# Causal masking of the score-maximum pieces moved from TensorE mask matmuls to VectorE, with the constants and their semaphore counts reworked

A Trainium2 kernel in raw Bass, reviewed for correctness before it was run.

## The reference

~~~python
import numpy as np
import jax
import jax.numpy as jnp
def _softmax(x, axis=-1):
    return jax.nn.softmax(x, axis=axis)
def _gelu(x):
    return jax.nn.gelu(x, approximate=True)
def _silu(x):
    return jax.nn.silu(x)
def _sigmoid(x):
    return jax.nn.sigmoid(x)
def _layernorm(x, axis=-1, eps=1e-05):
    m = jnp.mean(x, axis=axis, keepdims=True)
    v = jnp.var(x, axis=axis, keepdims=True)
    return (x - m) / jnp.sqrt(v + eps)
def _scatter_add(tgt, idx, src, axis=0):
    return tgt.at[idx].add(src)
def _segment_sum(src, seg, n):
    return jax.ops.segment_sum(src, seg, n)
kernel_name = 'mk_prb_d1_jaxref_r4_a417ac'
def setup_inputs(seed: int=0):
    np.random.seed(seed)
    _w = jnp.asarray
    def _L0_attn_setup():
        import jax, jax.numpy as jnp
        import numpy as np
        D_MODEL = 256
        N_HEAD = 16
        HEAD_DIM = D_MODEL // N_HEAD
        key = jax.random.key(seed)
        k1, k2, k3 = jax.random.split(key, 3)
        x = jax.random.normal(k1, (2, 512, D_MODEL), dtype=jnp.float32)
        w_in = jax.random.normal(k2, (3 * D_MODEL, D_MODEL), dtype=jnp.float32) * (1.0 / np.sqrt(D_MODEL))
        w_out = jax.random.normal(k3, (D_MODEL, D_MODEL), dtype=jnp.float32) * (1.0 / np.sqrt(D_MODEL))
        return {'x': x, 'w_in': w_in, 'w_out': w_out}
    _L0_attn_in = _L0_attn_setup()
    def _L0_ffn_setup():
        import jax, jax.numpy as jnp
        import numpy as np
        DIM = 256
        def _reference_tuple_inner(x, W_r, W_k, W_v, mu_r, mu_k):
            B, T, C = x.shape
            x_prev = jnp.concatenate([jnp.zeros((B, 1, C), x.dtype), x[:, :-1, :]], axis=1)
            xr = mu_r * x + (1.0 - mu_r) * x_prev
            xk = mu_k * x + (1.0 - mu_k) * x_prev
            r = jax.nn.sigmoid(jnp.einsum('btc,dc->btd', xr, W_r))
            k = jnp.einsum('btc,dc->btd', xk, W_k)
            k_act = jnp.square(jax.nn.relu(k))
            out = r * jnp.einsum('btc,dc->btd', k_act, W_v)
            new_state = x[:, -1, :]
            return (out, new_state)
        key = jax.random.key(seed)
        ks = jax.random.split(key, 6)
        B, T, C = (8, 512, DIM)
        x = jax.random.normal(ks[0], (B, T, C), dtype=jnp.float32)
        s = 1.0 / np.sqrt(C)
        W_r = jax.random.uniform(ks[1], (C, C), jnp.float32, -s, s)
        W_k = jax.random.uniform(ks[2], (C, C), jnp.float32, -s, s)
        W_v = jax.random.uniform(ks[3], (C, C), jnp.float32, -s, s)
        mu_r = jax.random.uniform(ks[4], (C,), jnp.float32)
        mu_k = jax.random.uniform(ks[5], (C,), jnp.float32)
        return {'x': x, 'W_r': W_r, 'W_k': W_k, 'W_v': W_v, 'mu_r': mu_r, 'mu_k': mu_k}
    _L0_ffn_in = _L0_ffn_setup()
    _d = {'L0_attn_x': _L0_attn_in['x'], 'L0_attn_w_in': _L0_attn_in['w_in'], 'L0_attn_w_out': _L0_attn_in['w_out'], 'L0_ffn_W_r': _L0_ffn_in['W_r'], 'L0_ffn_W_k': _L0_ffn_in['W_k'], 'L0_ffn_W_v': _L0_ffn_in['W_v'], 'L0_ffn_mu_r': _L0_ffn_in['mu_r'], 'L0_ffn_mu_k': _L0_ffn_in['mu_k']}
    _x0 = _d['L0_attn_x']
    _d['L0_attn_x'] = jax.random.normal(jax.random.fold_in(jax.random.key(seed), 1), (2, 2048, 256), dtype=_x0.dtype)
    del _x0
    return _d
def reference(L0_attn_x, L0_attn_w_in, L0_attn_w_out, L0_ffn_W_r, L0_ffn_W_k, L0_ffn_W_v, L0_ffn_mu_r, L0_ffn_mu_k):
    def _L0_attn_ref(x, w_in, w_out):
        import jax, jax.numpy as jnp
        import numpy as np
        D_MODEL = 256
        N_HEAD = 16
        HEAD_DIM = D_MODEL // N_HEAD
        B, T, D = x.shape
        qkv = jnp.einsum('btd,ed->bte', x, w_in)
        q, k, v = jnp.split(qkv, 3, axis=2)
        def heads(t):
            return t.reshape(B, T, N_HEAD, HEAD_DIM).transpose(0, 2, 1, 3)
        q, k, v = (heads(q), heads(k), heads(v))
        att = jnp.einsum('bhqd,bhkd->bhqk', q, k) / np.sqrt(HEAD_DIM).astype(np.float32)
        causal = jnp.tril(jnp.ones((T, T), dtype=bool))
        att = jnp.where(causal, att, 0.0)
        att = jax.nn.softmax(att, axis=-1)
        out = jnp.einsum('bhqk,bhkd->bhqd', att, v)
        out = out.transpose(0, 2, 1, 3).reshape(B, T, D)
        return jnp.einsum('btd,ed->bte', out, w_out)
    def _L0_ffn_ref(x, W_r, W_k, W_v, mu_r, mu_k):
        import jax, jax.numpy as jnp
        import numpy as np
        DIM = 256
        def _reference_tuple_inner(x, W_r, W_k, W_v, mu_r, mu_k):
            B, T, C = x.shape
            x_prev = jnp.concatenate([jnp.zeros((B, 1, C), x.dtype), x[:, :-1, :]], axis=1)
            xr = mu_r * x + (1.0 - mu_r) * x_prev
            xk = mu_k * x + (1.0 - mu_k) * x_prev
            r = jax.nn.sigmoid(jnp.einsum('btc,dc->btd', xr, W_r))
            k = jnp.einsum('btc,dc->btd', xk, W_k)
            k_act = jnp.square(jax.nn.relu(k))
            out = r * jnp.einsum('btc,dc->btd', k_act, W_v)
            new_state = x[:, -1, :]
            return (out, new_state)
        return _reference_tuple_inner(x, W_r, W_k, W_v, mu_r, mu_k)[0]
    x = L0_attn_x
    xn = _layernorm(x, axis=-1)
    x = x + _L0_attn_ref(xn, L0_attn_w_in, L0_attn_w_out) + _L0_ffn_ref(xn, L0_ffn_W_r, L0_ffn_W_k, L0_ffn_W_v, L0_ffn_mu_r, L0_ffn_mu_k)
    return x
_drawn_inputs = setup_inputs
def setup_inputs(seed=0):
    import zlib
    import numpy as np
    out = dict(_drawn_inputs(seed))
    spreads = {}
    factors = {'L0_ffn_W_r': 3.308, 'L0_ffn_mu_r': 6.652}
    for name, (base, spread) in spreads.items():
        noise = np.random.default_rng([zlib.crc32(name.encode()), seed]).standard_normal(out[name].shape)
        drawn = base * np.exp(spread * noise) if base else spread * noise
        out[name] = jnp.asarray(drawn.astype(out[name].dtype))
    for name, factor in factors.items():
        out[name] = (out[name] * factor).astype(out[name].dtype)
    return out
~~~

## The kernel before

This version passed the check below.

Parts that the change does not touch are left out, as marked.

~~~python
from contextlib import ExitStack
import concourse.bass as bass
from concourse import mybir
F32 = mybir.dt.float32
BF16 = mybir.dt.bfloat16
F32R = mybir.dt.float32r
ALU = mybir.AluOpType
ACT = mybir.ActivationFunctionType
AX_X = mybir.AxisListType.X
P = 128
B, T, C = 2, 2048, 256
H, HD = 16, 16
SCALE = 0.25
EPS = 1e-5
CC = C // P
CH = 512
NCH = T // CH
SUB = CH // P
NT = T // P
GH = 4
NG = H // GH
HW = 32
NEG = -1e30
LOWEST = -3e38
Q_PARTS = (0, 1, 0)
K_PARTS = (0, 0, 1)
ROWS = HD * len(Q_PARTS)
SHIFT_PARTS = 2
KROWS = ROWS + SHIFT_PARTS
HALF = 64
HEAD_AT = (0, 2, 1, 3)
PIECE0 = [SUB * (GH // 2) * u * (u + 1) // 2 for u in range(NCH + 1)]
PIECES = PIECE0[NCH]
AHEAD_FROM = 17
HALVES = 2
TOKEN_STEPS = 12
PIECES_FROM = TOKEN_STEPS + 8
PIECES_UNTIL = B * NCH * TOKEN_STEPS - 2
WEIGHT_AT = {(3, 3): 0, (3, 10): 1, (1, 2): 2, (2, 8): 3}
SV_AT = {(3, 2): 0, (3, 4): 1, (3, 7): 2, (3, 9): 3}
FIRST_SV_AT = {(0, 0): 0, (0, 1): 1, (0, 2): 2, (0, 3): 3}
MAX_STEPS = 4
NORM_STEPS = 4
LAG = 2
NORM_AT = GH * LAG + 1
KT0 = [SUB * u * (u + 1) // 2 for u in range(NCH + 1)]
KTILES = KT0[NCH]
SLOTS = KTILES * GH
OUT_AT = {**{(2, 8 + k): k for k in range(4)}, **{(3, k): 4 + k for k in range(16)}}
OUTS = B * NT
DIAGS = 8
OUT_CHUNKS = len(OUT_AT) // SUB
ORING = 4
PRING = 16
SRING = 3
MRING = 2
MBANKS = 2 * MRING
def piece(f):
    u = max(v for v in range(NCH) if PIECE0[v] <= f)
    js, pc = divmod(f - PIECE0[u], u + 1)
    j, s = divmod(js, SUB)
    return u, j, s, pc, (CH if pc < u else P * (s + 1))
def key_tiles(u):
    return SUB * (u + 1)
def first_query(u, kt):
    return P * max(0, kt - SUB * u)
def spread_pieces():
    halves = [(u, kt, half) for u in range(NCH) for kt in range(key_tiles(u)) for half in range(HALVES)]
    return {halves[(AHEAD_FROM * HALVES + f) % PIECES]: [f] for f in range(PIECES)}
SPREAD = spread_pieces()
HEAD_START = sum(len(SPREAD[u, kt, half]) for u, kt, half in SPREAD if KT0[u] + kt >= AHEAD_FROM)
def pieces_at(u, kt, half):
    return SPREAD[u, kt, half], KT0[u] + kt >= AHEAD_FROM
def score_uses(first, last):
    uses = []
    for u in range(NCH):
        for kt in range(key_tiles(u)):
# ... lines 78 to 82 left out
            uses += [("scores", (KT0[u] + kt) * GH + at) for at in range(GH // 2, GH)]
    return uses
def bank_of(what, which, G):
    first, last = G == 0, G == B * NG - 1
    before = sum(len(score_uses(g == 0, False)) for g in range(G))
    return (before + score_uses(first, last).index((what, which))) % SRING
def rows_of(h, rows):
    return slice(h // 2 * HALF, h // 2 * HALF + rows)
def pieces_beside_tokens(n, step):
    def until(at):
        return HEAD_START * min(max(0, at - PIECES_FROM), PIECES_UNTIL - PIECES_FROM) // (PIECES_UNTIL - PIECES_FROM)
    return range(until(n * TOKEN_STEPS + step), until(n * TOKEN_STEPS + step + 1))
def build(nc, x, w_in_t, w_r_t, w_k_t, w_v_t, w_out_t, mu_rk, out):
    parts_d = nc.dram_tensor("parts_d", [2, 2 * B, C, T], F32, kind="Internal").ap()
    vpad_d = nc.dram_tensor("vpad_d", [B * NG, P, NT, GH * HW], F32, kind="Internal").ap()
    ffn_d = nc.dram_tensor("ffn_d", [B * T, C], F32, kind="Internal").ap()
    with ExitStack() as whole:
        ident = whole.enter_context(nc.sbuf_tensor("ident", [P, P], F32))
        w_out_sb = whole.enter_context(nc.sbuf_tensor("w_out_sb", [P, CC, C], F32))
        consts_ready = whole.enter_context(nc.semaphore("consts_ready"))
# ... lines 103 to 107 left out
        with ExitStack() as ctx:
            attn_t = ctx.enter_context(nc.sbuf_tensor("attn_t", [P, B * CC, T], F32))
            stage_attention(nc, block, ops, stores, ident, attn_t, ffn_d, w_out_sb, out)
class Stores:
    CREDIT = 16
    PARTS = 2 * 2 * 16
    FREE = 2
    def __init__(self, nc, ctx):
        def sem(name):
            return ctx.enter_context(nc.semaphore(name))
# ... lines 118 to 120 left out
        self.gated_ready = sem("gated_ready")
    def parts_and_values(self, engine):
        for i in range(2):
            engine.wait_ge(self.parts_stored[i], self.CREDIT + NCH * self.PARTS)
            engine.wait_ge(self.v_stored[i], self.CREDIT + NCH * SUB * 16)
    def ffn(self, engine):
        for i in range(2):
            engine.wait_ge(self.ffn_stored[i], self.CREDIT + NCH * 16)
    def gates(self, engine):
        engine.wait_ge(self.gated_ready, self.FREE + B * NCH * 2)
class Operands:
    def __init__(self, nc, ctx, parts_d, vpad_d):
        def sb(name, shape, dt=F32):
            return ctx.enter_context(nc.sbuf_tensor(name, shape, dt))
        def sem(name):
            return ctx.enter_context(nc.semaphore(name))
        self.LOADS = len(Q_PARTS) * 2 * 16
        self.q_op = sb("q_op", [P, 2, GH // 2, T], F32R)
        self.k_op = sb("k_op", [P, 2, GH // 2, T], F32R)
        self.v_sb = sb("v_sb", [P, 2, NT, GH * HW])
        self.after = sb("after", [P, NT, GH, HD])
        self.v_after = sb("v_after", [P, 2, NT, GH * HW])
        self.keys_after = sb("keys_after", [P, P])
        self.ones = sb("ones", [P, P])
        self.mask16 = sb("mask16", [P, 2, P], BF16)
        self.pick16 = sb("pick16", [P, 2, P], BF16)
        self.part_max = sb("part_max", [P, NCH, GH * SUB, NCH + 1])
        self.row_max = sb("row_max", [P, NCH, GH, SUB])
        self.shift = sb("shift", [P, NCH, SUB, SHIFT_PARTS, GH])
        self.shift_t = sb("shift_t", [P, 2, HW])
        self.consts_set, self.consts_made = sem("consts_set"), sem("consts_made")
        self.q_loaded = [sem("q_loaded0"), sem("q_loaded1")]
        self.k_loaded = [sem("k_loaded0"), sem("k_loaded1")]
        self.v_loaded = [sem("v_loaded0"), sem("v_loaded1")]
        self.piece_ready, self.piece_reduced = sem("piece_ready"), sem("piece_reduced")
        self.max_ready = sem("max_ready")
        self.hi_ready, self.shift_ready = sem("shift_hi_ready"), sem("shift_ready")
        self.after_ready = sem("after_ready")
        self.ones_placed = sem("ones_placed")
        self.chunk_loaded = [sem(f"chunk_loaded{c}") for c in range(NCH)]
        self.shift_t_ready, self.shift_stored = sem("shift_t_ready"), sem("shift_stored")
        self.shift_loaded = [sem("shift_loaded0"), sem("shift_loaded1")]
        self.SHIFTS = SHIFT_PARTS * 2 * 16
        self.shift_d = nc.dram_tensor("shift_d", [2, SHIFT_PARTS, 2, GH // 2, CH], F32, kind="Internal").ap()
        self.parts_in = parts_d.rearrange("r (z b) (cc g e j d) t -> r z (b cc) g e d j t", b=B, cc=CC, g=2, e=2, j=GH // 2)
        self.v_in = vpad_d.rearrange("(i g) p t f -> i g p t f", g=2)
    def set_constants(self, pool):
        pool.memset(self.ones[:], 1.0).then_inc(self.consts_set, 1)
        pool.memset(self.mask16[:], 0.0).then_inc(self.consts_set, 1)
        pool.memset(self.pick16[:], 0.0).then_inc(self.consts_set, 1)
        pool.memset(self.part_max[:], 0.0).then_inc(self.consts_set, 1)
        pool.memset(self.after[:, NT - 1], 0.0).then_inc(self.consts_set, 1)
        pool.wait_ge(self.consts_set, 5)
        pool.affine_select(out=self.keys_after[:], in_=self.ones[:], compare_op=ALU.is_gt, fill=0.0, base=0,
                           pattern=[[-1, P]], channel_multiplier=1).then_inc(self.consts_made, 1)
        for e in range(2):
            rows = slice(e * HALF, (e + 1) * HALF)
            for half in range(2):
                pool.wait_ge(self.consts_made, 1 + 4 * e + 2 * half)
                mask, pick = self.mask16[rows, half], self.pick16[rows, half]
                pool.affine_select(out=mask, in_=mask, compare_op=ALU.is_ge, fill=NEG, base=half * HALF,
                                   pattern=[[-1, P]], channel_multiplier=1).then_inc(self.consts_made, 1)
                pool.wait_ge(self.consts_made, 2 + 4 * e + 2 * half)
                pool.affine_select(out=pick, in_=pick, compare_op=ALU.not_equal, fill=1.0, base=half * HALF,
                                   pattern=[[-1, P]], channel_multiplier=1).then_inc(self.consts_made, 1)
        pool.wait_ge(self.consts_made, 9)
        floor = self.part_max[:, NCH - 1].rearrange("p (h s) c -> p h s c", s=SUB)[:, :, SUB - 1, NCH]
        pool.affine_select(out=floor, in_=floor, compare_op=ALU.not_equal, fill=LOWEST,
                           base=-(P - 1), pattern=[[0, GH]], channel_multiplier=1).then_inc(self.consts_made, 1)
        for half in range(2):
            counts = self.v_after[:, half].rearrange("p t (h w) -> p t h w", w=HW)[:, :, :, HD:HW]
            pool.iota(counts, pattern=[[-P, NT], [0, GH], [0, HW - HD]], base=T - 1, channel_multiplier=-1,
                      allow_small_or_imprecise_dtypes=True).then_inc(self.consts_made, 1)
    def place_ones(self, sp):
        sp.wait_ge(self.consts_set, 5)
        for e in range(2):
            rows = self.k_op[e * HALF + ROWS:e * HALF + KROWS].rearrange("r p j (n w) -> r (p j n) w", w=P).bitcast(F32)
            sp.dma_start(rows, self.ones[0:SHIFT_PARTS].unsqueeze(1).broadcast_to([SHIFT_PARTS, GH * NT, P])).then_inc(self.ones_placed, 16)
    def load_scores(self, sp, i, p):
        for r in range(len(Q_PARTS)):
            for e in range(2):
                rows = slice(e * HALF + r * HD, e * HALF + (r + 1) * HD)
                sp.dma_start(self.q_op[rows, p].bitcast(F32),
                             self.parts_in[Q_PARTS[r], 0, i, p, e]).then_inc(self.q_loaded[p], 16)
                sp.dma_start(self.k_op[rows, p].bitcast(F32),
                             self.parts_in[K_PARTS[r], 1, i, p, e]).then_inc(self.k_loaded[p], 16)
    def load_chunk(self, sp, c):
        cols = slice(c * CH, (c + 1) * CH)
        for r in range(len(Q_PARTS)):
            for e in range(2):
                rows = slice(e * HALF + r * HD, e * HALF + (r + 1) * HD)
                sp.dma_start(self.q_op[rows, 0, :, cols].bitcast(F32),
                             self.parts_in[Q_PARTS[r], 0, 0, 0, e][:, :, cols]).then_inc(self.chunk_loaded[c], 16)
                sp.dma_start(self.k_op[rows, 0, :, cols].bitcast(F32),
                             self.parts_in[K_PARTS[r], 1, 0, 0, e][:, :, cols]).then_inc(self.chunk_loaded[c], 16)
    def loaded(self, p, groups):
        return (groups - (p == 0)) * self.LOADS
    def place_shift(self, sp, p, u, n):
        sp.wait_ge(self.shift_t_ready, n + 1)
        sp.wait_ge(self.shift_loaded[u % 2], (n // 2 + 1) * self.SHIFTS)
        by_block = self.shift_d[u % 2].rearrange("r e j (s b w) -> b s (r e j) w", s=SUB, w=HW)
        for b in range(P // HW):
            sp.dma_start(by_block[b], self.shift_t[b * HW:(b + 1) * HW, u % 2]).then_inc(self.shift_stored, 16)
        sp.wait_ge(self.shift_stored, (n + 1) * (P // HW) * 16)
        for part in range(SHIFT_PARTS):
            for e in range(2):
                row = e * HALF + ROWS + part
                sp.dma_start(self.q_op[row:row + 1, p, :, u * CH:(u + 1) * CH].bitcast(F32),
                             self.shift_d[u % 2, part, e].unsqueeze(0)).then_inc(self.shift_loaded[u % 2], 16)
    def load_values(self, sp, i, p):
        sp.dma_start(self.v_sb[:, p], self.v_in[i, p]).then_inc(self.v_loaded[p], 16)
    def add_up_after(self, pool, p, n, loads):
        pool.wait_ge(self.v_loaded[p], 16 * loads)
        values = self.v_sb[:, p].rearrange("p t (h w) -> p t h w", w=HW)
        for j in range(NT - 2, -1, -1):
            if j < NT - 2:
                pool.wait_ge(self.after_ready, n * (NT - 1) + NT - 2 - j)
            pool.tensor_tensor(self.after[:, j], self.after[:, j + 1], values[:, j + 1, :, 0:HD], ALU.add).then_inc(self.after_ready, 1)
    def score_piece(self, pe, ps_m, ring, f, p, base):
        u, j, s, pc, width = piece(f)
        pe.wait_ge(self.piece_reduced, base + f + 1 + MRING - ring)
        q0 = u * CH + s * P
        for e in (1, 0):
            rows = slice(e * HALF, e * HALF + ROWS)
            last = pe.matmul(ps_m[:, f % ring * 2 + e, 0:width], self.q_op[rows, p, j, q0:q0 + P],
                             self.k_op[rows, p, j, pc * CH:pc * CH + width], start=True, stop=(pc < u))
        if pc == u:
            for k in range(2):
                for e in (1, 0):
                    half = slice(e * HALF, (e + 1) * HALF)
                    last = pe.matmul(ps_m[:, f % ring * 2 + e, s * P + k * HALF:width], self.pick16[half, k],
                                     self.mask16[half, k, k * HALF:P], start=False, stop=(k == 1))
        last.then_inc(self.piece_ready, 1)
    def reduce_piece(self, dve, ps_m, ring, f, base):
        u, j, s, pc, width = piece(f)
        dve.wait_ge(self.piece_ready, base + f + 1)
        bank = f % ring * 2
        both = self.part_max[:, u].rearrange("p (e j s) c -> p e j s c", j=GH // 2, s=SUB)[:, :, j, s, pc]
        dve.tensor_reduce(both, ps_m[:, bank:bank + 2, 0:width], AX_X, ALU.max).then_inc(self.piece_reduced, 1)
    def max_step(self, dve, k, u, n, reduced):
        by_head = [self.shift[:, u, :, part].rearrange("p s h -> p h s") for part in range(SHIFT_PARTS)]
        if k == 0:
            dve.wait_ge(self.piece_reduced, reduced + MRING)
            dve.tensor_reduce(self.row_max[:, u].rearrange("p h s -> p (h s)"), self.part_max[:, u, :, 0:u + 2], AX_X,
                              ALU.max).then_inc(self.max_ready, 1)
        if k == 1:
            dve.wait_ge(self.max_ready, n + 1)
            dve.tensor_scalar(by_head[0].bitcast(F32R), self.row_max[:, u], -1.0, None, ALU.mult).then_inc(self.hi_ready, 1)
        if k == 2:
            dve.wait_ge(self.hi_ready, n + 1)
            dve.scalar_tensor_tensor(by_head[1], self.row_max[:, u], -1.0, by_head[0], ALU.mult,
                                     ALU.subtract).then_inc(self.shift_ready, 1)
        if k == 3:
            dve.wait_ge(self.shift_ready, n + 1)
            if n >= 2:
                dve.wait_ge(self.shift_stored, (n - 1) * (P // HW) * 16)
            dve.transpose(self.shift_t[:, u % 2], self.shift[:, u].rearrange("p s r h -> p (s r h)")).then_inc(self.shift_t_ready, 1)
    def after_piece(self, dve, f, n0, base, close):
        for u in range(NCH):
            k = f + 1 - PIECE0[u + 1]
            if k == 0 and close:
                for step in range(MAX_STEPS):
                    self.max_step(dve, step, u, n0 + u, base + PIECE0[u + 1])
            elif 0 <= k < MAX_STEPS and not (u == NCH - 1 or close):
                self.max_step(dve, k, u, n0 + u, base + PIECE0[u + 1])
def stage_tokens(nc, block, x, w_in_t, w_r_t, w_k_t, w_v_t, w_out_t, mu_rk,
                 parts_d, vpad_d, ffn_d, ident, w_out_sb, consts_ready, ops, stores):
    with ExitStack() as ctx:
        def sb(name, shape, dt=F32):
            return ctx.enter_context(nc.sbuf_tensor(name, shape, dt))
        def ps(name, shape):
            return ctx.enter_context(nc.psum_tensor(name, shape, F32))
        def sem(name):
            return ctx.enter_context(nc.semaphore(name))
# ... lines 295 to 318 left out
        ps_vr = ps("ps_vr", [P, 2, 2, C])
        ps_m = ps("ps_pieces", [P, 2, CH])
        w_in_loaded, weights_loaded, mu_loaded = sem("w_in_loaded"), sem("weights_loaded"), sem("mu_loaded")
        x_loaded = [sem("x_loaded0"), sem("x_loaded1")]
# ... lines 323 to 337 left out
        CREDIT, PARTS_STORED, FREE = stores.CREDIT, stores.PARTS, stores.FREE
        @block.sync
        def _(sp):
# ... lines 341 to 388 left out
            sp.sem_inc(gated_ready, FREE)
            sp.sem_inc(ops.piece_reduced, MRING)
            for half in range(2):
                sp.sem_inc(ops.shift_loaded[half], ops.SHIFTS)
# ... lines 393 to 395 left out
        def _(pool):
            def batch(b, last):
                for c in range(NCH):
# ... lines 399 to 404 left out
                    for half in range(2):
                        tiles = slice(half * 2, half * 2 + 2)
                        pool.wait_ge(gated_ready, FREE + n * 2 + half + 1)
                        pool.tensor_tensor(ffn[:, par, tiles], ffn[:, par, tiles], x_in[:, par, tiles],
                                           ALU.add).then_inc(ffn_ready, 1)
            pool.memset(ident[:], 0.0).then_inc(setup_done, 1)
            pool.memset(zeros[:], 0.0).then_inc(setup_done, 1)
            pool.wait_ge(setup_done, 2)
            pool.affine_select(out=ident[:], in_=ident[:], compare_op=ALU.not_equal, fill=1.0, base=0,
                               pattern=[[-1, P]], channel_multiplier=1).then_inc(consts_ready, 1)
            pool.memset(v_pad[:, :, :, :, HD:HW], 1.0).then_inc(setup_done, 1)
            ops.set_constants(pool)
            for b in range(B):
                batch(b, b == B - 1)
        def token_stats(dve, n, par, loads):
# ... lines 420 to 426 left out
            dve.wait_ge(aggr_ready, n * SUB + SUB)
            dve.tensor_scalar(var_eps[:], mean_var[:, :, 1], EPS, None, ALU.add).then_inc(var_ready, 1)
        def normalise_tokens(dve, n, par):
            dve.wait_ge(root_ready, n + 1)
# ... lines 431 to 435 left out
            dve.wait_ge(newton, n * 4 + 3)
            dve.tensor_scalar(fix[:], fix[:], -0.5, 1.5, ALU.mult, ALU.add).then_inc(newton, 1)
            dve.wait_ge(newton, n * 4 + 4)
            dve.tensor_tensor(rstd[:], inv_root[:], fix[:], ALU.mult).then_inc(rstd_ready, 1)
# ... lines 440 to 444 left out
        def _(dve):
# ... lines 446 to 449 left out
            def mix_tokens(n, z):
                for cc in range(CC):
                    dve.wait_ge(prev_ready, n * 4 + 2 * (1 - z) + cc + 1)
                    dve.scalar_tensor_tensor(mixed[:, z, cc], xn_t[:, cc, 1:CH + 1], mu[:, z, cc:cc + 1],
                                             mixed[:, z, cc], ALU.mult, ALU.add).then_inc(mixed_ready, 1)
            def low_part(n, par, j):
                dve.wait_ge(hi_ready, n * 4 + j + 1)
                dve.scalar_tensor_tensor(parts[:, par, 1, j], ps_qk[:, j % 2], SCALE if j < CC else 1.0,
                                         parts[:, par, 0, j], ALU.mult, ALU.subtract).then_inc(parts_ready, 1)
            def gate_half(n, par, half):
# ... lines 460 to 463 left out
            def batch(b, last):
                def pieces(c, step):
                    for f in pieces_beside_tokens(b * NCH + c, step):
                        ops.reduce_piece(dve, ps_m, 1, f, 0)
                        ops.after_piece(dve, f, 0, 0, False)
                for c in range(NCH):
                    par = c % 2
# ... lines 471 to 500 left out
            dve.wait_ge(mu_loaded, 16)
            dve.tensor_scalar(one_less_mu[:], mu[:], -1.0, 1.0, ALU.mult, ALU.add).then_inc(mu_ready, 1)
            dve.wait_ge(mu_ready, 1)
            for b in range(B):
                batch(b, b == B - 1)
        @block.scalar
        def _(act):
# ... lines 508 to 510 left out
            def keep_tokens(n, first):
                act.wait_ge(xt_ready, n + 1)
                act.copy(xn_t[:, :, 0:1], zeros[:] if first else xn_t[:, :, CH:CH + 1]).then_inc(halo_ready, 1)
                act.wait_ge(halo_ready, n + 1)
                act.copy(xn_t[:, :, 1:CH + 1], ps_xt[:]).then_inc(xn_t_ready, 1)
            def high_part(n, par, j):
                act.wait_ge(qk_ready, n * 4 + j + 1)
                act.activation(parts[:, par, 0, j].bitcast(F32R), ps_qk[:, j % 2], ACT.Copy,
                               scale=SCALE if j < CC else 1.0).then_inc(hi_ready, 1)
            def keep_v(n, par, half):
                act.wait_ge(v_ready, n * 2 + half + 1)
# ... lines 522 to 547 left out
            act.wait_ge(setup_done, 3)
            keep_tokens(0, True)
            for b in range(B):
                batch(b, b == B - 1)
        @block.tensor
        def _(pe):
# ... lines 554 to 559 left out
                        last = pe.transpose(ps_xt[:, cc, s * P:(s + 1) * P], xn[:, s, cc * P:(cc + 1) * P], ident[:])
                last.then_inc(xt_ready, 1)
            def project_qk(n, j):
                if j >= 2:
                    pe.wait_ge(parts_ready, n * 4 + j - 1)
                else:
                    pe.wait_ge(gated_ready, n * 2 + j + 1)
                for cc in range(CC):
                    last = pe.matmul(ps_qk[:, j % 2], w_in_sb[:, cc, j * P:(j + 1) * P],
                                     xn_t[:, cc, 1:CH + 1], start=(cc == 0), stop=(cc == CC - 1))
                last.then_inc(qk_ready, 1)
            def two_tiles(psum, half, lhs, weights):
                for s in range(2):
                    for cc in range(CC):
                        t = half * 2 + s
                        last = pe.matmul(psum[:, s], lhs[:, cc, t * P:(t + 1) * P], weights[:, cc],
                                         start=(cc == 0), stop=(cc == CC - 1))
                return last
            def batch(b, last_batch):
                def pieces(c, step):
                    at = (b * NCH + c, step)
                    some = pieces_beside_tokens(*at)
                    for f in some:
                        if f == 0:
                            pe.wait_ge(ops.consts_made, 10)
                        if f in PIECE0:
                            pe.wait_ge(ops.chunk_loaded[PIECE0.index(f)], 2 * ops.LOADS)
                        ops.score_piece(pe, ps_m, 1, f, 0, 0)
                for c in range(NCH):
                    n = b * NCH + c
                    pe.wait_ge(xn_t_ready, n + 1)
                    for j in range(2):
                        project_qk(n, j)
                        pieces(c, j)
                    for half in range(2):
                        pe.wait_ge(gate_ready, n * 2 + half + 1)
                        two_tiles(ps_vr[:, half], half, xn_t[:, :, 1:CH + 1], w_in_sb[:, :, 2 * C:3 * C]).then_inc(v_ready, 1)
                        pieces(c, 2 + half)
                    for j in range(2, 4):
                        project_qk(n, j)
                        pieces(c, 2 + j)
                    pe.wait_ge(weights_loaded, 16 * 4)
                    pe.wait_ge(mixed_ready, n * 4 + 2)
                    for m in range(CC):
                        for cc in range(CC):
                            last = pe.matmul(ps_xt[:, m], w_k_sb[:, cc, m * P:(m + 1) * P], mixed[:, 1, cc],
                                             start=(cc == 0), stop=(cc == CC - 1))
                        if m == CC - 1:
                            last.then_inc(kt_ready, 1)
# ... lines 609 to 627 left out
def stage_attention(nc, block, ops, stores, ident, attn_t, ffn_d, w_out_sb, out):
    with ExitStack() as ctx:
        def sb(name, shape, dt=F32):
            return ctx.enter_context(nc.sbuf_tensor(name, shape, dt))
        def ps(name, shape):
            return ctx.enter_context(nc.psum_tensor(name, shape, F32))
        def sem(name):
            return ctx.enter_context(nc.semaphore(name))
# ... lines 636 to 642 left out
        ps_s = ps("ps_s", [P, SRING, CH])
        ps_m = ps("ps_m", [P, MBANKS, CH])
        ps_o = ps("ps_o", [P, CH])
        weight_ready, diag_ready = sem("weight_ready"), sem("diag_ready")
# ... lines 647 to 659 left out
        STORES = GH * 16
        USED = PRING // GH
        q_op, k_op, v_sb, after, v_after = ops.q_op, ops.k_op, ops.v_sb, ops.after, ops.v_after
        keys_after, ones, row_max, shift_loaded, SHIFTS = ops.keys_after, ops.ones, ops.row_max, ops.shift_loaded, ops.SHIFTS
        q_loaded, k_loaded, after_ready, max_ready, shift_ready = (
# ... lines 665 to 667 left out
        def unit_of(i, p, u):
            return (i * 2 + p) * NCH + u
        def weighed_to(n):
            return n // NCH * KTILES + KT0[n % NCH] + USED
        @block.sync
        def _(sp):
# ... lines 674 to 679 left out
            def store_chunk(n):
                sp.wait_ge(total_ready, SUB * (n + 1))
                sp.dma_start(out_tiles[n], total[n % ORING]).then_inc(out_stored[n % ORING], 16)
            def group(i, p, first=False, last=False):
                if not first:
                    keep_normed(i - 1 + p, 1 - p, NCH - 1)
# ... lines 686 to 714 left out
            for half in range(2):
                sp.sem_inc(normed_stored[half], STORES)
            group(0, 0, first=True)
            for i in range(B * CC - 1):
                group(i, 1)
                group(i + 1, 0)
            group(B * CC - 1, 1, last=True)
            for s in normed_stored:
                sp.wait_ge(s, STORES * (1 + B * NG * NCH // 2))
# ... lines 724 to 726 left out
        def _(pool):
            def spread_weight(u, n):
# ... lines 729 to 731 left out
                for d in range(DIAGS):
                    some = slice(d * GH * SUB // DIAGS, (d + 1) * GH * SUB // DIAGS)
                    pool.tensor_tensor(diag_weight[:, u % 2, some], ident[:].unsqueeze(1).broadcast_to([P, GH * SUB // DIAGS, P]),
                                       masked_weight[:, u, some].unsqueeze(2).broadcast_to([P, GH * SUB // DIAGS, P]),
# ... lines 736 to 740 left out
            def group(i, p, first=False, last=False):
                G = i * 2 + p
                for u in range(NCH):
# ... lines 744 to 756 left out
                    for kt in range(SUB * u, SUB * u + SUB):
                        for h in range(GH):
# ... lines 759 to 761 left out
                            blk = probs[:, slot % PRING, 0:P]
                            pool.affine_select(out=blk, in_=blk, compare_op=ALU.is_ge, fill=0.0, base=0,
                                               pattern=[[1, P]], channel_multiplier=-1).then_inc(probs_masked, 1)
                    if last and u == NCH - 1:
                        load_chunk(B * NCH - 1)
# ... lines 767 to 770 left out
            stores.ffn(pool)
            group(0, 0, first=True)
            for i in range(B * CC - 1):
                group(i, 1)
                group(i + 1, 0)
            group(B * CC - 1, 1, last=True)
        @block.scalar
        def _(act):
            def weight(n, u):
                act.wait_ge(max_ready, n + 1)
                act.activation(masked_weight[:, u], row_max[:, u].rearrange("p h s -> p (h s)"), ACT.Exp,
                               scale=-1.0).then_inc(weight_ready, 1)
            def keep_suffix(p, quad, n, bank):
                act.wait_ge(suffix_ready, n + 1)
                act.copy(v_after[:, p, quad * SUB:(quad + 1) * SUB].rearrange("p s (h w) -> p (s h) w", w=HW)[:, :, 0:HD],
                         ps_s[:, bank, 0:SUB * GH * HD].rearrange("p (f d) -> p f d", d=HD)).then_inc(v_after_ready, 1)
            def keep_sums(n, par):
                act.wait_ge(masked_done, n + 2)
# ... lines 789 to 791 left out
            def group(i, p, first=False, last=False):
                G = i * 2 + p
                for u in range(NCH):
                    nxt = NCH if u == NCH - 1 else 0
                    for kt in range(key_tiles(u)):
                        width = CH - first_query(u, kt)
                        act.wait_ge(probs_used, G * KTILES + KT0[u] + kt + 1)
                        for h in range(GH):
                            slot = (KT0[u] + kt) * GH + h
                            act.wait_ge(scores_ready, G * SLOTS + slot + 1)
                            act.activation(probs[:, slot % PRING, 0:width],
                                           ps_s[:, bank_of("scores", slot, i * 2 + p), 0:width], ACT.Exp).then_inc(probs_ready, 1)
                            if h != GH // 2 - 1:
                                continue
# ... lines 806 to 818 left out
            for u in range(2):
                weight(u, u)
            group(0, 0, first=True)
            for i in range(B * CC - 1):
                group(i, 1)
                group(i + 1, 0)
            group(B * CC - 1, 1, last=True)
        @block.vector
        def _(dve):
# ... lines 828 to 846 left out
            def add_tile(k):
                n, t = divmod(k, SUB)
                dve.wait_ge(ffn_loaded[n % ORING], 16 * (n // ORING + 1))
                dve.wait_ge(y_ready, k + 1)
                dve.tensor_tensor(total[n % ORING][:, t], total[n % ORING][:, t], ps_m[:, k % MBANKS, 0:C],
                                  ALU.add).then_inc(total_ready, 1)
            def group(i, p, first=False, last=False):
                G = i * 2 + p
                for u in range(NCH):
                    for hs in range(key_tiles(u) * GH):
                        some, ahead = pieces_at(u, hs // GH, hs % GH // 2)
                        if hs % 2 == 0 and not (ahead and last):
                            base = (G + ahead) * PIECES
                            for f in some:
                                ops.reduce_piece(dve, ps_m, MRING, f, base)
                                ops.after_piece(dve, f, unit_of(i, p, NCH * ahead), base, f + 1 == PIECES)
                        for back, since in ((1, hs), (2, hs + key_tiles(u - 1) * GH)):
                            k, between = divmod(since - NORM_AT, GH)
# ... lines 865 to 868 left out
                if last:
                    for k in range(NORM_STEPS):
                        norm_step(k, unit_of(i, p, NCH - 1), 1, G * (NCH // 2) + (NCH - 1) // 2)
                    for k in range(len(OUT_AT), OUTS):
                        add_tile(k)
            group(0, 0, first=True)
            for i in range(B * CC - 1):
                group(i, 1)
                group(i + 1, 0)
            group(B * CC - 1, 1, last=True)
        @block.tensor
        def _(pe):
            def wait_for_bank(what, which, i, p, first, last):
                uses = score_uses(first, last)
                G = i * 2 + p
# ... lines 884 to 889 left out
                elif uses[at][0] == "own suffix":
                    pe.wait_ge(v_after_ready, uses[at][1] + 1)
                else:
                    pe.wait_ge(v_after_ready, (G + 1) * 4 + uses[at][1] + 1)
            def sum_suffix(p, quad, n, bank):
                pe.wait_ge(after_ready, (n + 1) * (NT - 1))
                tiles = slice(quad * SUB, (quad + 1) * SUB)
# ... lines 897 to 899 left out
                pe.matmul(ps_s[:, bank, 0:width], ones[:], after[:, tiles].rearrange("p s h d -> p (s h d)"),
                          start=False, stop=True).then_inc(suffix_ready, 1)
            def score_tile(u, kt, at, i, p, first, last):
                slot = (KT0[u] + kt) * GH + at
# ... lines 904 to 907 left out
                pe.matmul(ps_s[:, bank_of("scores", slot, i * 2 + p), 0:CH - q0], k_op[rows, p, h % 2, kt * P:(kt + 1) * P],
                          q_op[rows, p, h % 2, u * CH + q0:(u + 1) * CH], start=True, stop=True).then_inc(scores_ready, 1)
            def weigh_values(p, u, kt, G):
                n = G * NCH + u
# ... lines 912 to 934 left out
            def output_tile(k):
                n, t = divmod(k, SUB)
                b, c = divmod(n, NCH)
                if k < MBANKS:
                    pe.wait_ge(ops.piece_reduced, B * NG * PIECES + MRING)
                else:
                    pe.wait_ge(total_ready, k + 1 - MBANKS)
# ... lines 942 to 946 left out
            def between_scores(i, p, u, kt, first, last):
                G = i * 2 + p
# ... lines 949 to 961 left out
            def group(i, p, first=False, last=False):
                G = i * 2 + p
# ... lines 964 to 995 left out
            for c in range(NCH):
                pe.wait_ge(ops.chunk_loaded[c], 2 * ops.LOADS)
            pe.wait_ge(ops.piece_reduced, HEAD_START + MRING)
            stores.gates(pe)
            group(0, 0, first=True)
# ... lines 1001 to 1004 left out
def kernel(L0_attn_x, L0_attn_w_in, L0_attn_w_out, L0_ffn_W_r, L0_ffn_W_k, L0_ffn_W_v, L0_ffn_mu_r, L0_ffn_mu_k):
    import numpy as np
    import concourse.bacc as bacc
    from concourse.bass_utils import run_bass_kernel_spmd
    def laid(a, turn=False):
        a = np.asarray(a)
        return np.ascontiguousarray(a.T if turn else a)
# ... lines 1012 to 1022 left out
    args = [nc.dram_tensor(name, a.shape, F32, kind="ExternalInput").ap() for name, a in inputs.items()]
    y = nc.dram_tensor("y", (B * T, C), F32, kind="ExternalOutput").ap()
# ... lines 1025 to 1028 left out
~~~

## The change

The pass that finds each query row's maximum score used to add the causal mask in PSUM with four small bf16 matmuls per diagonal piece. The new version drops those matmuls and the two bf16 constants. VectorE instead reduces the unmasked columns directly, then runs a fused add-and-max of the diagonal 128x128 block against one fp32 mask for each of the two heads. The fused op's maximum goes to the spare column `pc + 1` of `part_max` with a starting value of 0.0, so the floor for masked scores is kept.

~~~diff
--- before.py
+++ after.py
@@ -141,11 +141,11 @@
         self.after = sb("after", [P, NT, GH, HD])
         self.v_after = sb("v_after", [P, 2, NT, GH * HW])
         self.keys_after = sb("keys_after", [P, P])
         self.ones = sb("ones", [P, P])
-        self.mask16 = sb("mask16", [P, 2, P], BF16)
-        self.pick16 = sb("pick16", [P, 2, P], BF16)
+        self.mask = sb("mask", [P, P])
         self.part_max = sb("part_max", [P, NCH, GH * SUB, NCH + 1])
+        self.masked = sb("masked", [P, 2, P])
         self.row_max = sb("row_max", [P, NCH, GH, SUB])
         self.shift = sb("shift", [P, NCH, SUB, SHIFT_PARTS, GH])
         self.shift_t = sb("shift_t", [P, 2, HW])
         self.consts_set, self.consts_made = sem("consts_set"), sem("consts_made")
@@ -165,35 +165,26 @@
         self.parts_in = parts_d.rearrange("r (z b) (cc g e j d) t -> r z (b cc) g e d j t", b=B, cc=CC, g=2, e=2, j=GH // 2)
         self.v_in = vpad_d.rearrange("(i g) p t f -> i g p t f", g=2)
     def set_constants(self, pool):
         pool.memset(self.ones[:], 1.0).then_inc(self.consts_set, 1)
-        pool.memset(self.mask16[:], 0.0).then_inc(self.consts_set, 1)
-        pool.memset(self.pick16[:], 0.0).then_inc(self.consts_set, 1)
+        pool.memset(self.mask[:], 0.0).then_inc(self.consts_set, 1)
         pool.memset(self.part_max[:], 0.0).then_inc(self.consts_set, 1)
         pool.memset(self.after[:, NT - 1], 0.0).then_inc(self.consts_set, 1)
-        pool.wait_ge(self.consts_set, 5)
+        pool.wait_ge(self.consts_set, 4)
         pool.affine_select(out=self.keys_after[:], in_=self.ones[:], compare_op=ALU.is_gt, fill=0.0, base=0,
                            pattern=[[-1, P]], channel_multiplier=1).then_inc(self.consts_made, 1)
-        for e in range(2):
-            rows = slice(e * HALF, (e + 1) * HALF)
-            for half in range(2):
-                pool.wait_ge(self.consts_made, 1 + 4 * e + 2 * half)
-                mask, pick = self.mask16[rows, half], self.pick16[rows, half]
-                pool.affine_select(out=mask, in_=mask, compare_op=ALU.is_ge, fill=NEG, base=half * HALF,
-                                   pattern=[[-1, P]], channel_multiplier=1).then_inc(self.consts_made, 1)
-                pool.wait_ge(self.consts_made, 2 + 4 * e + 2 * half)
-                pool.affine_select(out=pick, in_=pick, compare_op=ALU.not_equal, fill=1.0, base=half * HALF,
-                                   pattern=[[-1, P]], channel_multiplier=1).then_inc(self.consts_made, 1)
-        pool.wait_ge(self.consts_made, 9)
+        pool.affine_select(out=self.mask[:], in_=self.mask[:], compare_op=ALU.is_ge, fill=NEG, base=0,
+                           pattern=[[-1, P]], channel_multiplier=1).then_inc(self.consts_made, 1)
+        pool.wait_ge(self.consts_made, 2)
         floor = self.part_max[:, NCH - 1].rearrange("p (h s) c -> p h s c", s=SUB)[:, :, SUB - 1, NCH]
         pool.affine_select(out=floor, in_=floor, compare_op=ALU.not_equal, fill=LOWEST,
                            base=-(P - 1), pattern=[[0, GH]], channel_multiplier=1).then_inc(self.consts_made, 1)
         for half in range(2):
             counts = self.v_after[:, half].rearrange("p t (h w) -> p t h w", w=HW)[:, :, :, HD:HW]
             pool.iota(counts, pattern=[[-P, NT], [0, GH], [0, HW - HD]], base=T - 1, channel_multiplier=-1,
                       allow_small_or_imprecise_dtypes=True).then_inc(self.consts_made, 1)
     def place_ones(self, sp):
-        sp.wait_ge(self.consts_set, 5)
+        sp.wait_ge(self.consts_set, 4)
         for e in range(2):
             rows = self.k_op[e * HALF + ROWS:e * HALF + KROWS].rearrange("r p j (n w) -> r (p j n) w", w=P).bitcast(F32)
             sp.dma_start(rows, self.ones[0:SHIFT_PARTS].unsqueeze(1).broadcast_to([SHIFT_PARTS, GH * NT, P])).then_inc(self.ones_placed, 16)
     def load_scores(self, sp, i, p):
@@ -242,22 +233,24 @@
         q0 = u * CH + s * P
         for e in (1, 0):
             rows = slice(e * HALF, e * HALF + ROWS)
             last = pe.matmul(ps_m[:, f % ring * 2 + e, 0:width], self.q_op[rows, p, j, q0:q0 + P],
-                             self.k_op[rows, p, j, pc * CH:pc * CH + width], start=True, stop=(pc < u))
-        if pc == u:
-            for k in range(2):
-                for e in (1, 0):
-                    half = slice(e * HALF, (e + 1) * HALF)
-                    last = pe.matmul(ps_m[:, f % ring * 2 + e, s * P + k * HALF:width], self.pick16[half, k],
-                                     self.mask16[half, k, k * HALF:P], start=False, stop=(k == 1))
+                             self.k_op[rows, p, j, pc * CH:pc * CH + width], start=True, stop=True)
         last.then_inc(self.piece_ready, 1)
     def reduce_piece(self, dve, ps_m, ring, f, base):
         u, j, s, pc, width = piece(f)
         dve.wait_ge(self.piece_ready, base + f + 1)
         bank = f % ring * 2
-        both = self.part_max[:, u].rearrange("p (e j s) c -> p e j s c", j=GH // 2, s=SUB)[:, :, j, s, pc]
-        dve.tensor_reduce(both, ps_m[:, bank:bank + 2, 0:width], AX_X, ALU.max).then_inc(self.piece_reduced, 1)
+        by_pair = self.part_max[:, u].rearrange("p (e j s) c -> p e j s c", j=GH // 2, s=SUB)[:, :, j, s]
+        if pc < u:
+            dve.tensor_reduce(by_pair[:, :, pc], ps_m[:, bank:bank + 2, 0:width], AX_X, ALU.max).then_inc(self.piece_reduced, 1)
+            return
+        if s > 0:
+            dve.tensor_reduce(by_pair[:, :, pc], ps_m[:, bank:bank + 2, 0:s * P], AX_X, ALU.max)
+        for e in range(2):
+            last = dve.tensor_tensor_reduce(self.masked[:, e], ps_m[:, bank + e, s * P:width], self.mask[:], 1.0,
+                                            self.floor[:, 0:1] if False else 0.0, ALU.add, ALU.max, by_pair[:, e, pc + 1:pc + 2])
+        last.then_inc(self.piece_reduced, 1)
     def max_step(self, dve, k, u, n, reduced):
         by_head = [self.shift[:, u, :, part].rearrange("p s h -> p h s") for part in range(SHIFT_PARTS)]
         if k == 0:
             dve.wait_ge(self.piece_reduced, reduced + MRING)
@@ -580,9 +573,9 @@
                     at = (b * NCH + c, step)
                     some = pieces_beside_tokens(*at)
                     for f in some:
                         if f == 0:
-                            pe.wait_ge(ops.consts_made, 10)
+                            pe.wait_ge(ops.consts_made, 3)
                         if f in PIECE0:
                             pe.wait_ge(ops.chunk_loaded[PIECE0.index(f)], 2 * ops.LOADS)
                         ops.score_piece(pe, ps_m, 1, f, 0, 0)
                 for c in range(NCH):
~~~

## The check

The check is the build for the chip, then a run in the instruction-level simulator with its race detector on. The run must end, and the outputs must be finite and agree with the reference within bounds. The ways it can end:

A. it passes
B. a data race: two accesses to the same memory (SBUF, PSUM or DRAM) that nothing orders, a PSUM bank conflict among them
C. a semaphore race: a wait that different increments can meet, or an increment or clear that is not ordered with a wait and can change what the wait sees
D. deadlock or hang: instructions wait on each other for ever, whether the build finds the cycle, the simulator stops, or the run times out
E. NaN or inf turns up in an output or on the way
F. wrong values: finite, but they differ from the reference by more than the check allows
G. a read of memory that was never written or still holds another tile's data, or an access out of bounds
H. the build refuses the kernel: no space, an operand or instruction that the hardware rules do not allow, or a check of the builder such as low-precision accumulation
I. the chip stops the program with an error

## The review, before the run

**Semaphore counts.** `consts_set` now gets four increments: ones, mask, part_max and after. Both visible waits ask for 4.
- `consts_made` gets keys_after 1, mask 2, floor 3, then two iotas for 5.
- PE waits for 3 at `f == 0`. PE then increments `piece_ready`, on which VectorE waits, so `mask` and `part_max` are ready before VectorE uses them.
- No visible wait still asks for 10 or 12.
- `piece_reduced` still rises once per piece, on the last fused op. The early `return` for `pc < u` carries its own increment.

**Indices.** `by_pair` is [P, e, c]. A diagonal piece has `pc == u`, so column `u + 1` is at most 4 of 5, and `max_step` reads `0:u + 2`.
- With `s == 0`, column `u` is never written and keeps the memset zero, which is a valid floor there.
- PSUM columns `s * P:width` are 128 wide and match `mask` and `masked[:, e]`.

**Numerics.** The mask keeps key <= query, with queries on partitions, which is correct. Adding 0 is exact, and -1e30 is finite.
- The LOWEST floor for the last query is overwritten by a maximum started at 0. That only changes the softmax shift, and that row's masked count is 0.
- `self.floor` does not exist, but the `if False` arm is never evaluated.

**PSUM.** The fused op takes one PSUM input and one SBUF input, which the Trainium skill's PSUM page allows. PE reuses a bank only after `piece_reduced`, which the piece's last VectorE read raises. The earlier reads have no increment of their own, and they rely on VectorE completing in order.

**Build.** The fused op with `ALU.add`, `ALU.max` and a positional accumulator is new to the visible code, so its signature and legality are unproven. SBUF use grows by 512 bytes per partition: 1536 added, 1024 removed. The attention stage looks fairly full.

**Least trusted: the scratch `masked`.** It has one slot per `e` and none per piece. Every diagonal piece writes both slots. The question is what orders piece f's write after piece f-1's.
- In the token stage ring is 1. PE waits for `base + f + 2`. Less the credit of 2, that is f pieces reduced, so piece f-1 is finished and observed through `piece_ready`.
- In the attention stage ring is 2. PE waits for `base + f + 1`, which is f-1 real reductions beyond base, so only pieces 0..f-2 are finished.
- For u >= 1, diagonal pieces are at least two apart, so they are ordered.
- For u = 0, `u + 1` is 1 and pieces 0..7 are all diagonal and consecutive. They run ahead at `KT0[u] + kt` = 17..20, in every group but the last.
- When VectorE starts piece 2, its wait on `piece_ready` proves only piece 0 reduced. Piece 1's writes to `masked[:, 0]` and `masked[:, 1]` are not covered by any observed semaphore.
- For piece 1 to 2 no visible VectorE wait fills the gap. Visible norm steps start at `hs` 9 and repeat every 4, so the last falls at 21, before piece 1 at `hs` 22.

Only VectorE program order separates these writes. The skill's VectorE page warns that same-engine dependencies are not made safe by the drain, though its measurements are of read-after-write.

The surrounding code synchronises even a same-engine write-after-read: `act.wait_ge(halo_ready, n + 1)` sits between two ACT copies. That suggests the detector wants a wait for such pairs. If it accepts in-order writes on VectorE, nothing else found here is broken. The old code wrote a distinct `part_max` location per piece and had no shared scratch.

Chances: A 34%, B 38%, C 2%, D 3%, E 1%, F 3%, G 1%, H 17%, I 1%.

Forecast: B.

## The result

The version failed with a data race.

~~~text
RaceCondition: Single-core race (core 0)
WRITE(masked) without proper synchronization with prior op WRITE(masked) which is DVE instruction #481, but this WRITE is only synchronized with DVE instructions through #479.
Prior Instruction I-7811 : DVE TENSOR_TENSOR_REDUCE_ADD_MAX wait:S[piece_ready]>=81 out=[dt.float32@masked_set:[[256, 128], [1, 128]], dt.float32@part_max_set+1:[[320, 128], [1, 1]]] in=[dt.float32@ps_m_set:[[2048, 128], [1, 128]], dt.float32@mask_set:[[128, 128], [1, 128]], 0, 1] isa_opcode=174 verify=True op_name=TENSOR_TENSOR_REDUCE_ADD_MAX rd1_en=True subdim=0 shape=CustomDveShape.TTSS imm2=0.0 row=1 perf_max=0 stateful=False 
Current Instruction I-7818 : DVE TENSOR_TENSOR_REDUCE_ADD_MAX out=[dt.float32@masked_set:[[256, 128], [1, 128]], dt.float32@part_max_set+6:[[320, 128], [1, 1]]] in=[dt.float32@ps_m_set+1152:[[2048, 128], [1, 128]], dt.float32@mask_set:[[128, 128], [1, 128]], 0, 1] isa_opcode=174 verify=True op_name=TENSOR_TENSOR_REDUCE_ADD_MAX rd1_en=True subdim=0 shape=CustomDveShape.TTSS imm2=0.0 row=1 perf_max=0 stateful=False 
~~~

## The repair

A later version passed the same check. Against the failing version:

~~~diff
--- before.py
+++ after.py
@@ -138,19 +138,19 @@
         self.q_op = sb("q_op", [P, 2, GH // 2, T], F32R)
         self.k_op = sb("k_op", [P, 2, GH // 2, T], F32R)
         self.v_sb = sb("v_sb", [P, 2, NT, GH * HW])
         self.after = sb("after", [P, NT, GH, HD])
         self.v_after = sb("v_after", [P, 2, NT, GH * HW])
         self.keys_after = sb("keys_after", [P, P])
         self.ones = sb("ones", [P, P])
         self.mask = sb("mask", [P, P])
         self.part_max = sb("part_max", [P, NCH, GH * SUB, NCH + 1])
-        self.masked = sb("masked", [P, 2, P])
+        self.floor = sb("floor", [P, 2])
         self.row_max = sb("row_max", [P, NCH, GH, SUB])
         self.shift = sb("shift", [P, NCH, SUB, SHIFT_PARTS, GH])
         self.shift_t = sb("shift_t", [P, 2, HW])
         self.consts_set, self.consts_made = sem("consts_set"), sem("consts_made")
         self.q_loaded = [sem("q_loaded0"), sem("q_loaded1")]
         self.k_loaded = [sem("k_loaded0"), sem("k_loaded1")]
         self.v_loaded = [sem("v_loaded0"), sem("v_loaded1")]
         self.piece_ready, self.piece_reduced = sem("piece_ready"), sem("piece_reduced")
         self.max_ready = sem("max_ready")
@@ -161,35 +161,35 @@
         self.shift_t_ready, self.shift_stored = sem("shift_t_ready"), sem("shift_stored")
         self.shift_loaded = [sem("shift_loaded0"), sem("shift_loaded1")]
         self.SHIFTS = SHIFT_PARTS * 2 * 16
         self.shift_d = nc.dram_tensor("shift_d", [2, SHIFT_PARTS, 2, GH // 2, CH], F32, kind="Internal").ap()
         self.parts_in = parts_d.rearrange("r (z b) (cc g e j d) t -> r z (b cc) g e d j t", b=B, cc=CC, g=2, e=2, j=GH // 2)
         self.v_in = vpad_d.rearrange("(i g) p t f -> i g p t f", g=2)
     def set_constants(self, pool):
         pool.memset(self.ones[:], 1.0).then_inc(self.consts_set, 1)
         pool.memset(self.mask[:], 0.0).then_inc(self.consts_set, 1)
+        pool.memset(self.floor[:], 0.0).then_inc(self.consts_set, 1)
         pool.memset(self.part_max[:], 0.0).then_inc(self.consts_set, 1)
         pool.memset(self.after[:, NT - 1], 0.0).then_inc(self.consts_set, 1)
-        pool.wait_ge(self.consts_set, 4)
+        pool.wait_ge(self.consts_set, 5)
         pool.affine_select(out=self.keys_after[:], in_=self.ones[:], compare_op=ALU.is_gt, fill=0.0, base=0,
                            pattern=[[-1, P]], channel_multiplier=1).then_inc(self.consts_made, 1)
         pool.affine_select(out=self.mask[:], in_=self.mask[:], compare_op=ALU.is_ge, fill=NEG, base=0,
                            pattern=[[-1, P]], channel_multiplier=1).then_inc(self.consts_made, 1)
         pool.wait_ge(self.consts_made, 2)
-        floor = self.part_max[:, NCH - 1].rearrange("p (h s) c -> p h s c", s=SUB)[:, :, SUB - 1, NCH]
-        pool.affine_select(out=floor, in_=floor, compare_op=ALU.not_equal, fill=LOWEST,
-                           base=-(P - 1), pattern=[[0, GH]], channel_multiplier=1).then_inc(self.consts_made, 1)
+        pool.affine_select(out=self.floor[:], in_=self.floor[:], compare_op=ALU.not_equal, fill=LOWEST,
+                           base=-(P - 1), pattern=[[0, 2]], channel_multiplier=1).then_inc(self.consts_made, 1)
         for half in range(2):
             counts = self.v_after[:, half].rearrange("p t (h w) -> p t h w", w=HW)[:, :, :, HD:HW]
             pool.iota(counts, pattern=[[-P, NT], [0, GH], [0, HW - HD]], base=T - 1, channel_multiplier=-1,
                       allow_small_or_imprecise_dtypes=True).then_inc(self.consts_made, 1)
     def place_ones(self, sp):
-        sp.wait_ge(self.consts_set, 4)
+        sp.wait_ge(self.consts_set, 5)
         for e in range(2):
             rows = self.k_op[e * HALF + ROWS:e * HALF + KROWS].rearrange("r p j (n w) -> r (p j n) w", w=P).bitcast(F32)
             sp.dma_start(rows, self.ones[0:SHIFT_PARTS].unsqueeze(1).broadcast_to([SHIFT_PARTS, GH * NT, P])).then_inc(self.ones_placed, 16)
     def load_scores(self, sp, i, p):
         for r in range(len(Q_PARTS)):
             for e in range(2):
                 rows = slice(e * HALF + r * HD, e * HALF + (r + 1) * HD)
                 sp.dma_start(self.q_op[rows, p].bitcast(F32),
                              self.parts_in[Q_PARTS[r], 0, i, p, e]).then_inc(self.q_loaded[p], 16)
@@ -241,20 +241,21 @@
         dve.wait_ge(self.piece_ready, base + f + 1)
         bank = f % ring * 2
         by_pair = self.part_max[:, u].rearrange("p (e j s) c -> p e j s c", j=GH // 2, s=SUB)[:, :, j, s]
         if pc < u:
             dve.tensor_reduce(by_pair[:, :, pc], ps_m[:, bank:bank + 2, 0:width], AX_X, ALU.max).then_inc(self.piece_reduced, 1)
             return
         if s > 0:
             dve.tensor_reduce(by_pair[:, :, pc], ps_m[:, bank:bank + 2, 0:s * P], AX_X, ALU.max)
         for e in range(2):
-            last = dve.tensor_tensor_reduce(self.masked[:, e], ps_m[:, bank + e, s * P:width], self.mask[:], 1.0,
-                                            self.floor[:, 0:1] if False else 0.0, ALU.add, ALU.max, by_pair[:, e, pc + 1:pc + 2])
+            block = ps_m[:, bank + e, s * P:width]
+            floor = self.floor[:, 0:1] if u == NCH - 1 and s == SUB - 1 else 0.0
+            last = dve.tensor_tensor_reduce(block, block, self.mask[:], 1.0, floor, ALU.add, ALU.max, by_pair[:, e, pc + 1:pc + 2])
         last.then_inc(self.piece_reduced, 1)
     def max_step(self, dve, k, u, n, reduced):
         by_head = [self.shift[:, u, :, part].rearrange("p s h -> p h s") for part in range(SHIFT_PARTS)]
         if k == 0:
             dve.wait_ge(self.piece_reduced, reduced + MRING)
             dve.tensor_reduce(self.row_max[:, u].rearrange("p h s -> p (h s)"), self.part_max[:, u, :, 0:u + 2], AX_X,
                               ALU.max).then_inc(self.max_ready, 1)
         if k == 1:
             dve.wait_ge(self.max_ready, n + 1)
~~~

## Which parts matter

Each of these was run through the same check:

- only the part of the repair at lines 186 to 186 (from `sp.wait_ge(self.consts_set, 4)`) of the failing version: deadlocked ("DeadlockException: Deadlock detected! / simulate(): machine quiescent with 23 timeline(s) still parked — deadlock: /   core 0 I-1023: parked on SemWait { wait: SyncWait { sync_type: semaphore, id: 145, ant_name: Some("xt_ready"), wait_mode: sem_ge_imm, wait_value: Some(3), wait_reg: None }, receive_overhead_ns: 8 }")
- the repair without its part at lines 170 to 172 (from `pool.memset(self.part_max[:], 0.0).then_inc(self.consts_set, 1)`) of the failing version: read memory that it had not written, or went out of bounds ("RuntimeError: Attempt to read data for sbuf tensor floor (id: 17) accessed memory that's uninitialized")
- the repair without its part at lines 178 to 180 (from `floor = self.part_max[:, NCH - 1].rearrange("p (h s) c -> p h s c", s=`) of the failing version: passed the check
- the repair without its part at lines 186 to 186 (from `sp.wait_ge(self.consts_set, 4)`) of the failing version: passed the check

## Why

**The fault.** Every diagonal piece writes the scratch `self.masked[:, e]`. It has one slot per `e` and none per piece:

`last = dve.tensor_tensor_reduce(self.masked[:, e], ps_m[:, bank + e, s * P:width], self.mask[:], 1.0,`

Two consecutive diagonal pieces therefore write the same bytes from VectorE. Between pieces 0 and 1 at base 80 only VectorE's program order stands, and the race detector does not count that as synchronization for these writes.

**Placing the message.** `PIECE0` is 0, 8, 24, 48, 80, so `PIECES` is 80.
- The prior instruction waits for `piece_ready` >= 81, which is `base + f + 1` with base 80 and f = 0. Its `part_max` offset of 1 is u = 0, e = 0, j = 0, s = 0, column 1.
- The current instruction reads `ps_m` at offset 1152 = 2 * 512 + 128, which is bank 2, s = 1. Its `part_max` offset of 6 is 1 * 5 + 1. This is f = 1, e = 0.
- Both write `masked` at offset 0.

**Why nothing orders them.** For f = 1 with ring 2, PE waits for `piece_reduced` >= 80 + 1 + 1 = 82. Two of those are the credit from `sp.sem_inc(ops.piece_reduced, MRING)`. That leaves 80 reductions, all from the preceding group's 80 pieces, so `piece_ready` >= 82 says nothing about this group's piece 0. PE runs a bank ahead by design.

**Why it did not strike earlier.**
- In the token stage ring is 1, and PE waits until the previous piece is reduced.
- For u >= 1, neighbouring diagonal pieces within a group are at least two apart, and the two-bank handshake covers that distance.
- The last piece of one group and piece 0 of the next are adjacent. There `after_piece` closes the group, and `max_step` makes VectorE itself wait for `piece_reduced` at `reduced + MRING`.
- Pieces 0 and 1 at base 80 are thus the first exposed pair. If the `#` numbers count VectorE instructions in order, #479 fits `max_step` k = 2, on whose `shift_ready` k = 3 waits. Some lines are left out, so this last point is not settled.

**What cures it.** The repair deletes `masked` and makes the elementwise result overwrite its own input: `dve.tensor_tensor_reduce(block, block, ...)`. The block lies in bank `f % ring * 2 + e`. While pieces run, that bank is next written by PE's matmul for piece f + ring, which waits for piece f's `piece_reduced`, and VectorE's next write there waits for that matmul through `piece_ready`. This supplies real ordering; it does not merely hide the pair.

**What does not matter to the race.**
- The new `floor` tensor carries LOWEST for the last query. The repair without its part at lines 178 to 180 passed, so moving that value out of `part_max` was not needed for this check.
- The memset part at 170 to 172 is needed because the repaired code reads `self.floor`; without it the run read uninitialized memory.
- The wait of 5 in `place_ones` was not needed for this check, since the repair without it passed. Put alone on the failing version, it asks for five `consts_set` increments where only four exist, so the sync engine can never pass it. That agrees with the deadlock reported.

The in-place output with a constant floor of 0.0 should be the smallest repair (not run). A separate `masked` slot per ring position should also be ordered by the same handshake (not run).

## On a chip

Probably only the checker objects. The elementwise result in `masked` is never read: the repair deletes the tensor and still passes, and the two pieces' maxima go to separate elements of `part_max`. This rests on the code; the skill's VectorE page measures harm for same-engine read-after-write, and nothing shown measures two writes to a dead scratch.

## The review in hindsight

The forecast and the cause were right. The deciding step was counting the two-piece credit against the single scratch: "so only pieces 0..f-2 are finished", followed by the remark that the eight u = 0 pieces are all diagonal and consecutive.

One detail differed from the report. The review took piece 1 to piece 2 as its example, because a norm step falls at `hs` 21, between piece 0 at `hs` 20 and piece 1 at `hs` 22. The tool reported pieces 0 and 1 of base 80. The review's own rule already covered f = 1, where no piece of the group is proven finished; the norm step evidently brought no ordering with piece 0.

It left open whether the detector accepts in-order writes on one engine. The message settles that it does not for these VectorE writes. The review also did not remark that nothing visible reads `masked`, which would have separated the check's verdict from harm on the chip.

## What to carry to other kernels

When an instruction gains a full-size output that only its accumulator makes useful, treat that output as a buffer like any other, even if nobody reads it. Count its slots against how far the producer may run ahead: one slot under a two-bank credit can leave neighbouring trips unordered, and this detector did not accept VectorE's program order between two writes in place of a semaphore. Overwriting an input that already has its own handshake can give the scratch an ordering for free, if nothing needs that input afterwards; check that the handshake covers the new write. When adding or removing a semaphore increment, recount every wait on it, because a wait of 5 over four increments went with a deadlock in one of the runs here.
